# A change to a kernel

A Trainium2 kernel in Tile for eight cores. Each change is traced through the code before it is run; then its result is given, and at the end why.

## The inputs

From the reference program:

~~~python
kernel_name = 'mk_seq_postln_d1_jaxref_r4_55e439'
~~~

The reference program's inputs, by name, type and shape, before any split over the cores:

~~~text
L0_attn_x: bfloat16 [2, 2048, 256]
L0_attn_Wq: bfloat16 [1024, 256]
L0_attn_Wk: bfloat16 [1024, 256]
L0_attn_Wv: bfloat16 [256, 256]
L0_attn_Wdl: bfloat16 [192, 256]
L0_attn_Wdt: bfloat16 [16, 256]
L0_attn_Wout: bfloat16 [256, 256]
L0_attn_A_log: bfloat16 [16]
L0_attn_dt_bias: bfloat16 [16]
L0_attn_Lp: bfloat16 [16, 12]
L0_attn_ln_g: bfloat16 [256]
L0_attn_ln_b: bfloat16 [256]
L0_ffn_wf: bfloat16 [256, 256]
L0_ffn_uf: bfloat16 [256, 256]
L0_ffn_bf: bfloat16 [256]
L0_ffn_wi: bfloat16 [256, 256]
L0_ffn_ui: bfloat16 [256, 256]
L0_ffn_bi: bfloat16 [256]
L0_ffn_wc: bfloat16 [256, 256]
L0_ffn_uc: bfloat16 [256, 256]
L0_ffn_bc: bfloat16 [256]
L0_ffn_wo: bfloat16 [256, 256]
L0_ffn_uo: bfloat16 [256, 256]
L0_ffn_bo: bfloat16 [256]
L0_ffn_in_c: bfloat16 [256]
~~~

## The kernel

This version passes the check below.

~~~python
import ml_dtypes
import numpy as np
import concourse.bass as bass
from concourse import mybir
from concourse.kernels.custom_comms.mesh import tile_mesh_allgather_device
from concourse.libnrt import PhysicalAddress, get_dma_mask_from_physical
from concourse.libnrt_rust import logical_to_physical_core_id
BF = mybir.dt.bfloat16
F32 = mybir.dt.float32
AF = mybir.ActivationFunctionType
ALU = mybir.AluOpType
GROUPS = [list(range(8))]
NODES = [32, 16, 8, 4, 2, 1]
KOFF = [0, 32, 48, 56, 60, 62]
def input_shard_spec():
    return {"L0_attn_x": (None, ("core_a", "core_b", "hbm"), None)}
def core_address(logical, arm):
    return PhysicalAddress.from_phys(logical_to_physical_core_id(logical, arm.node_id_4), node_id=arm.node_id_4)
def _const_table():
    tau = np.arange(128)
    ident = np.eye(128, dtype=np.float32)
    mr = np.zeros((128, 64), np.float32)
    ml = np.zeros((128, 64), np.float32)
    for l in range(1, 7):
        for t in range(128):
            k = KOFF[l - 1] + ((t % 64) >> l)
            if t & (1 << (l - 1)):
                mr[t, k] = 1.0
            else:
                ml[t, k] = 1.0
    id64 = (np.arange(64)[None, :] == (tau % 64)[:, None]).astype(np.float32)
    deltas = []
    for l in range(1, 8):
        half = 1 << (l - 1)
        d = np.zeros((128, 128), np.float32)
        for t in range(128):
            m = ((t >> l) << l) + half
            if t & half:
                d[m : t + 1, t] = 1.0
            else:
                d[t + 1 : m, t] = 1.0
        deltas.append(d)
    deltas.append((tau[:, None] <= tau[None, :]).astype(np.float32))
    deltas.append((tau[:, None] > tau[None, :]).astype(np.float32))
    deltas.append(np.ones((128, 128), np.float32))
    return np.concatenate([ident, mr, ml, id64] + deltas, axis=1).astype(ml_dtypes.bfloat16)
SOURCES = [[0, 2, 4, 6], [0, 1, 4, 5], [0, 1, 2, 3]]
def _rank_table():
    tab = np.zeros((8, 20), np.float32)
    for p in range(8):
        tab[p, 0:8] = np.arange(8) < p
        for l, srcs in enumerate(SOURCES):
            for j, r in enumerate(srcs):
                tab[p, 8 + 4 * l + j] = 0.0 if r < p and (r >> l) == (p >> l) ^ 1 else -30000.0
    return tab
def kernel(tc, ins, outs):
    nc = tc.nc
    out = outs[0]
    I = {k[3:]: v for k, v in ins.items()}
    pid = nc.sync.partition_id()
    ctab = nc.inline_tensor(_const_table(), name="ctab")
    rtab = nc.inline_tensor(_rank_table(), name="rtab")
    NCT = 128 + 64 * 3 + 1280
    with (
        tc.sbuf_pool(name="sb", bufs=1) as sb,
        tc.sbuf_pool(name="wk", bufs=2) as wk,
        tc.psum_pool(name="pa", bufs=4) as pap,
        tc.psum_pool(name="pb", bufs=4) as pbp,
    ):
        def pm():
            return pap.tile([128, 512], F32, name="ma", tag="a")
        def pf():
            return pbp.tile([128, 512], F32, name="mb", tag="b")
        def pta():
            return pap.tile([128, 1024], BF, name="ta", tag="a")
        def ptb():
            return pbp.tile([128, 1024], BF, name="tb", tag="b")
        x_nat = sb.tile([128, 4, 256], BF, name="x_nat")
        ct = sb.tile([128, NCT], BF, name="ct")
        xT = sb.tile([128, 2, 512], BF, name="xT")
        wdT = sb.tile([128, 2, 208], BF, name="wdT")
        wvT = sb.tile([128, 2, 256], BF, name="wvT")
        wkT = sb.tile([128, 2, 1024], BF, name="wkT")
        wqT = sb.tile([128, 2, 1024], BF, name="wqT")
        woT = sb.tile([128, 2, 256], BF, name="woT")
        fT = sb.tile([128, 8, 2, 256], BF, name="fT")
        wdt_n = sb.tile([16, 256], BF, name="wdt_n")
        wdl_n = sb.tile([96, 2, 256], BF, name="wdl_n")
        bc_small = sb.tile([128, 16 + 16 + 192], BF, name="bc_small")
        gb = sb.tile([128, 2, 256], BF, name="gb")
        rm = sb.tile([128, 20], F32, name="rm")
        suf = sb.tile([128, 8, 16], F32, name="suf")
        nc.vector.memzero(suf[:, 7, :])
        vec = sb.tile([8, 128], BF, name="vec")
        bo = sb.tile([128, 256], BF, name="bo")
        nc.gpsimd.memzero(bo[:])
        nc.scalar.dma_start(out=x_nat[:], in_=I["attn_x"][:, :, :].rearrange("b (c p) d -> p (b c) d", p=128))
        nc.scalar.dma_start(out=wdt_n[:], in_=I["attn_Wdt"][:, :])
        nc.scalar.dma_start(out=wdl_n[:], in_=I["attn_Wdl"][:, :].rearrange("(o p) d -> p o d", p=96))
        nc.sync.dma_start(out=ct[:, 0:128], in_=ctab[:, 0:128])
        nc.sync.dma_start_transpose(out=wkT[:], in_=I["attn_Wk"][:, :])
        nc.sync.dma_start_transpose(out=wvT[:], in_=I["attn_Wv"][:, :])
        nc.sync.dma_start_transpose(out=wqT[:], in_=I["attn_Wq"][:, :])
        nc.sync.dma_start(out=ct[:, 128:], in_=ctab[:, 128:])
        nc.sync.dma_start(out=rm[:], in_=rtab[bass.ds(pid, 1), :].squeeze(0).partition_broadcast(128))
        nc.scalar.dma_start(out=bc_small[:, 0:16], in_=I["attn_A_log"][:].partition_broadcast(128))
        nc.scalar.dma_start(out=bc_small[:, 16:32], in_=I["attn_dt_bias"][:].partition_broadcast(128))
        nc.scalar.dma_start(out=bc_small[:, 32:224], in_=I["attn_Lp"][:, :].flatten().partition_broadcast(128))
        for i, nm in enumerate(["ffn_bf", "ffn_bi", "ffn_bc", "ffn_in_c"]):
            nc.gpsimd.dma_start(out=vec[2 * i : 2 * i + 2, :], in_=I[nm][:].rearrange("(k p) -> k p", p=128))
        nc.gpsimd.dma_start(out=bo[0:1, :], in_=I["ffn_bo"][:].unsqueeze(0))
        nc.gpsimd.dma_start(out=gb[:, 0, :], in_=I["attn_ln_g"][:].partition_broadcast(128))
        nc.gpsimd.dma_start(out=gb[:, 1, :], in_=I["attn_ln_b"][:].partition_broadcast(128))
        ident = ct[:, 0:128]
        mr = ct[:, 128:192]
        ml = ct[:, 192:256]
        id64 = ct[:, 256:320]
        def delta(i):
            return ct[:, 320 + 128 * i : 448 + 128 * i]
        ones1 = sb.tile([128, 128], BF, name="ones1")
        nc.gpsimd.memset(ones1[:], 1.0)
        warm = sb.tile([128, 512], BF, name="warm")
        nc.vector.memzero(warm[:])
        pw = pm()
        for i in range(7):
            nc.tensor.matmul(pw[:], lhsT=warm[:, 0:128], rhs=warm[:], start=True, stop=True)
        mrx = sb.tile([128, 64, 16], BF, name="mrx")
        mlx = sb.tile([128, 64, 16], BF, name="mlx")
        nc.gpsimd.tensor_copy(out=mlx[:], in_=ml.unsqueeze(2).broadcast_to([128, 64, 16]))
        nc.gpsimd.tensor_copy(out=mrx[:], in_=mr.unsqueeze(2).broadcast_to([128, 64, 16]))
        s7 = sb.tile([128, 4, 8, 2, 16], BF, name="s7")
        s8 = sb.tile([128, 2, 8, 2, 16], BF, name="s8")
        sl = sb.tile([128, 2, 3, 8, 2, 16], BF, name="sl")
        nc.vector.memzero(s7[:])
        nc.vector.memzero(s8[:])
        nc.vector.memzero(sl[:])
        mhalf = sb.tile([128, 4], F32, name="mhalf")
        nc.vector.memset(mhalf[:], -0.5)
        xr = sb.tile([128, 2, 2, 64, 16], BF, name="xr")
        xl = sb.tile([128, 2, 2, 64, 16], BF, name="xl")
        nc.vector.memzero(xr[:, :, :, 63, :])
        nc.vector.memzero(xl[:, :, :, 63, :])
        w = sb.tile([128, 4, 2, 512], BF, name="w")
        y0 = sb.tile([128, 4, 256], BF, name="y0")
        y7 = sb.tile([128, 4, 256], BF, name="y7")
        y8 = sb.tile([128, 2, 256], BF, name="y8")
        y9 = sb.tile([128, 4, 3, 256], BF, name="y9")
        nc.vector.memzero(y7[0:64])
        def ord5(ap):
            return ap.rearrange("p t (c two b q) -> p t b two c q", b=2, two=2, c=2)
        def hv(ap):
            return ap.rearrange("p (q two d) -> p two q d", two=2, d=16)
        zdt = sb.tile([128, 1, 64], F32, name="zdt")
        zl = sb.tile([128, 12, 64], F32, name="zl")
        dtp = sb.tile([128, 64], F32, name="dtp")
        sp = sb.tile([128, 12, 64], BF, name="sp")
        g = sb.tile([128, 64], F32, name="g")
        gs = sb.tile([128, 2, 64], BF, name="gs")
        e = sb.tile([128, 10, 64], BF, name="e")
        a = sb.tile([128, 8, 64], BF, name="a")
        send = sb.tile([128, 288], BF, name="send")
        xrT = sb.tile([128, 4, 8, 128], BF, name="xrT")
        xlT = sb.tile([128, 4, 8, 128], BF, name="xlT")
        ev, av = ord5(e[:]), ord5(a[:])
        def build(eng, dst, src, mk, c):
            for l in range(6):
                n, k0 = NODES[l], KOFF[l]
                eng.tensor_mul(
                    out=dst[:, c, :, k0 : k0 + n, :],
                    in0=src[:, l, c * 32 : c * 32 + 32].rearrange("p (two u) -> p two u", two=2).unsqueeze(2).broadcast_to([128, 2, n, 16]),
                    in1=mk[:, k0 : k0 + n, :].unsqueeze(1).broadcast_to([128, 2, n, 16]))
        def masks(c, b, src, dst, eng):
            t = ptb()
            for pr in range(8):
                nc.tensor.transpose(t[:, pr * 128 : pr * 128 + 128], src[:, c, :, :, b * 8 + pr].rearrange("p two k -> p (two k)"), ident)
            o = dst[:, 2 * b + c].rearrange("p a b -> p (a b)")
            if eng is nc.scalar:
                return nc.scalar.copy(out=o, in_=t[:])
            return eng.tensor_copy(out=o, in_=t[:])
        with tc.manual_schedule(engines={mybir.EngineType.PE, mybir.EngineType.Pool}):
            dg = sb.tile([128, 64, 64], BF, name="dg")
            qT = sb.tile([128, 8, 512], BF, name="qT")
            kT = sb.tile([128, 8, 512], BF, name="kT")
            kn = sb.tile([128, 4, 1024], BF, name="kn")
            v = sb.tile([128, 4, 256], BF, name="v")
            v9 = sb.tile([128, 4, 256], BF, name="v9")
            v8 = sb.tile([128, 2, 256], BF, name="v8")
            v7 = sb.tile([64, 4, 256], BF, name="v7")
            every = sb.tile([128, 8, 288], BF, name="every")
            av9 = sb.tile([128, 3, 4, 16], BF, name="av9")
            xb = sb.tile([128, 4, 256], F32, name="xb")
            def diag(c):
                nc.gpsimd.tensor_mul(
                    out=dg[:, c * 32 : c * 32 + 32, :],
                    in0=id64.unsqueeze(1).broadcast_to([128, 32, 64]),
                    in1=sp[:, 0, c * 32 : c * 32 + 32].unsqueeze(2).broadcast_to([128, 32, 64]))
            def vscale(eng, dst, bc, typ, ps=slice(0, 128)):
                n = ps.stop - ps.start
                eng.tensor_mul(out=hv(dst), in0=hv(v[ps, bc, :]), in1=ev[ps, typ, bc // 2, :, bc % 2].unsqueeze(3).broadcast_to([n, 2, 8, 16]))
            def ktp(pr):
                p = pm()
                for dk in range(2):
                    nc.tensor.matmul(p[:], lhsT=wkT[:, dk, pr * 128 : pr * 128 + 128], rhs=xT[:, dk, :], start=dk == 0, stop=dk == 1)
                if pr in (2, 3, 4, 5):
                    nc.vector.tensor_copy(out=kT[:, pr, :], in_=p[:])
                else:
                    nc.scalar.copy(out=kT[:, pr, :], in_=p[:])
            def qtp(pr):
                p = pm()
                for dk in range(2):
                    nc.tensor.matmul(p[:], lhsT=wqT[:, dk, pr * 128 : pr * 128 + 128], rhs=xT[:, dk, :], start=dk == 0, stop=dk == 1)
                nc.scalar.activation(out=qT[:, pr, :], in_=p[:], func=AF.Copy, scale=0.125)
            t = ptb()
            for dk in range(2):
                for bc in range(4):
                    nc.tensor.transpose(t[:, dk * 512 + bc * 128 : dk * 512 + bc * 128 + 128], x_nat[:, bc, dk * 128 : dk * 128 + 128], ident)
            nc.vector.tensor_copy(out=xT[:].rearrange("p a b -> p (a b)"), in_=t[:])
            t = ptb()
            for dk in range(2):
                nc.tensor.transpose(t[:, dk * 208 : dk * 208 + 16], wdt_n[:, dk * 128 : dk * 128 + 128], ident[0:16, 0:16])
                for o in range(2):
                    nc.tensor.transpose(t[:, dk * 208 + 16 + o * 96 : dk * 208 + 112 + o * 96], wdl_n[:, o, dk * 128 : dk * 128 + 128], ident[0:96, 0:96])
            nc.vector.tensor_copy(out=wdT[:].rearrange("p a b -> p (a b)"), in_=t[:, 0:416])
            aexp = sb.tile([128, 16], F32, name="aexp")
            nc.scalar.activation(out=aexp[:], in_=bc_small[:, 0:16], func=AF.Exp)
            junk = sb.tile([128, 2], F32, name="junk")
            nc.scalar.activation(out=junk[:, 0:1], in_=aexp[:, 0:1], func=AF.Softplus)
            aneg = sb.tile([128, 2, 2, 2, 8], F32, name="aneg")
            for b in range(2):
                nc.vector.tensor_scalar_mul(out=aneg[:, :, :, b, :], in0=aexp[:].rearrange("p (q two) -> p two q", two=2).unsqueeze(1).broadcast_to([128, 2, 2, 8]), scalar1=-1.0)
            zv = ord5(zl[:])
            zd = ord5(zdt[:])
            ps4 = []
            for bc in range(4):
                b, c = bc // 2, bc % 2
                p = pf()
                ps4.append(p)
                for dk in range(2):
                    nc.tensor.matmul(p[:, 0:208], lhsT=xT[:, dk, bc * 128 : bc * 128 + 128], rhs=wdT[:, dk, :], start=dk == 0, stop=dk == 1)
                nc.vector.tensor_add(out=zd[:, 0, b, :, c, :], in0=p[:, 0:16].rearrange("p (q two) -> p two q", two=2), in1=bc_small[:, 16:32].rearrange("p (q two) -> p two q", two=2))
            nc.scalar.activation(out=dtp[:], in_=zdt[:, 0, :], func=AF.Softplus)
            for bc in range(4):
                b, c = bc // 2, bc % 2
                nc.vector.tensor_mul(
                    out=zv[:, 0:12, b, :, c, :].rearrange("p l two q -> p two q l"),
                    in0=ps4[bc][:, 16:208].rearrange("p (q two l) -> p two q l", two=2, l=12),
                    in1=bc_small[:, 32:224].rearrange("p (q two l) -> p two q l", two=2, l=12))
            nc.vector.tensor_mul(out=g[:], in0=dtp[:], in1=aneg[:].rearrange("p c t b q -> p (c t b q)"))
            nc.vector.tensor_copy(out=gs[:, 0], in_=g[:])
            nc.vector.tensor_sub(out=gs[:, 1], in0=g[:], in1=gs[:, 0])
            nc.scalar.activation(out=sp[:].rearrange("p a b -> p (a b)"), in_=zl[:].rearrange("p a b -> p (a b)"), func=AF.Softplus)
            nc.scalar.activation(out=junk[:, 1:2], in_=sp[:, 11, 63:64], func=AF.Exp)
            diag(0)
            for pr in range(7):
                ktp(pr)
            pe0 = pf()
            pe1 = pf()
            for l in range(7):
                o = pe0[:, l * 64 : l * 64 + 64]
                for hl in range(2):
                    nc.tensor.matmul(o, lhsT=delta(l), rhs=gs[:, hl], start=hl == 0, stop=hl == 1)
            for c, dm in ((1, 7), (0, 8)):
                o = pe0[:, 448:512].rearrange("p (c r) -> p c r", c=2)[:, c]
                for hl in range(2):
                    nc.tensor.matmul(o, lhsT=delta(dm), rhs=gs[:, hl].rearrange("p (c r) -> p c r", c=2)[:, c], start=hl == 0, stop=hl == 1)
            for ti, dm, c_in, c_out in ((0, 7, 0, 1), (1, 8, 1, 0)):
                o = pe1[:, ti * 64 : ti * 64 + 64]
                for hl in range(2):
                    nc.tensor.matmul(o, lhsT=delta(dm), rhs=gs[:, hl], start=hl == 0, stop=False)
                o2 = o.rearrange("p (c r) -> p c r", c=2)[:, c_out]
                for hl in range(2):
                    nc.tensor.matmul(o2, lhsT=delta(9), rhs=gs[:, hl].rearrange("p (c r) -> p c r", c=2)[:, c_in], start=False, stop=hl == 1)
            o = pe1[:, 128:160]
            for c in range(2):
                for hl in range(2):
                    nc.tensor.matmul(o, lhsT=delta(9), rhs=gs[:, hl].rearrange("p (c r) -> p c r", c=2)[:, c], start=c == 0 and hl == 0, stop=c == 1 and hl == 1)
            nc.scalar.activation(out=e[:, 0:8, :].rearrange("p a b -> p (a b)"), in_=pe0[:], func=AF.Exp)
            nc.scalar.activation(out=e[:, 8:10, :].rearrange("p a b -> p (a b)"), in_=pe1[:, 0:128], func=AF.Exp)
            ktp(7)
            nc.vector.tensor_mul(out=a[:], in0=sp[:, 1:9, :], in1=e[:, 0:8, :])
            build(nc.vector, xl, e, mlx, 0)
            build(nc.vector, xr, a, mrx, 0)
            for bc in range(4):
                p = pm()
                for dk in range(2):
                    nc.tensor.matmul(p[:, 0:256], lhsT=xT[:, dk, bc * 128 : bc * 128 + 128], rhs=wvT[:, dk, :], start=dk == 0, stop=dk == 1)
                nc.scalar.copy(out=v[:, bc, :], in_=p[:, 0:256])
            for b in range(2):
                vscale(nc.gpsimd, v8[:, b, :], 2 * b, 7)
            for bc in range(4):
                vscale(nc.gpsimd, v7[:, bc, :], bc, 6, slice(0, 64))
            for bc in range(4):
                t = pta()
                for pr in range(8):
                    nc.tensor.transpose(t[:, pr * 128 : pr * 128 + 128], kT[:, pr, bc * 128 : bc * 128 + 128], ident)
                if bc % 2:
                    nc.vector.tensor_copy(out=kn[:, bc, :], in_=t[:])
                else:
                    nc.scalar.copy(out=kn[:, bc, :], in_=t[:])
            for bc in range(4):
                vscale(nc.vector, v9[:, bc, :], bc, 9)
            for h2 in range(2):
                ps = slice(64 * h2, 64 * h2 + 64)
                nc.vector.tensor_copy(out=send[ps, 256:272], in_=pe1[ps, 128 + 16 * h2 : 144 + 16 * h2])
                nc.vector.tensor_sub(out=send[ps, 272:288], in0=pe1[ps, 128 + 16 * h2 : 144 + 16 * h2], in1=send[ps, 256:272])
            for pr in range(4):
                qtp(pr)
            for b in range(2):
                masks(0, b, xl, xlT, nc.vector)
            p9 = pf()
            for b in range(2):
                for pr in range(8):
                    for c in range(2):
                        bc = 2 * b + c
                        nc.tensor.matmul(p9[:, b * 256 + pr * 32 : b * 256 + pr * 32 + 32], lhsT=kn[:, bc, pr * 128 : pr * 128 + 128], rhs=v9[:, bc, pr * 32 : pr * 32 + 32], start=c == 0, stop=c == 1)
            for h2 in range(2):
                ps = slice(64 * h2, 64 * h2 + 64)
                nc.vector.tensor_copy(out=send[ps, 0:256].rearrange("p (d q) -> p q d", d=16), in_=p9[ps, :].rearrange("p (q two d) -> p two q d", two=2, d=16)[:, h2])
            tile_mesh_allgather_device(tc, every[:], send[:], "R p f -> S p R f", replica_groups=GROUPS)
            nc.sync.dma_start_transpose(out=woT[:], in_=I["attn_Wout"][:, :])
            for i, nm in enumerate(["wf", "wi", "wc", "wo", "uf", "ui", "uc", "uo"]):
                nc.sync.dma_start_transpose(out=fT[:, i, :, :], in_=I["ffn_" + nm][:, :])
            build(nc.gpsimd, xl, e, mlx, 1)
            diag(1)
            nc.gpsimd.tensor_add(out=xb[:], in0=x_nat[:], in1=gb[:, 1, :].unsqueeze(1).broadcast_to([128, 4, 256]))
            for b in range(2):
                masks(0, b, xr, xrT, nc.vector if b else nc.scalar)
            for pr in range(4, 8):
                qtp(pr)
            build(nc.vector, xr, a, mrx, 1)
            yas = [sb.tile([128, 2, 7, 256], BF, name="ya%d" % c) for c in range(2)]
            for c in range(2):
                nc.gpsimd.memzero(yas[c][:])
            def tiles(bc, pool=False):
                b, c = bc // 2, bc % 2
                sco = [pm(), pm()]
                for pr in range(8):
                    for blk in range(2):
                        op = slice(64 * blk, 64 * blk + 64)
                        tk = slice(bc * 128 + blk * 64, bc * 128 + blk * 64 + 64)
                        for par in range(2):
                            rp = slice(64 * par, 64 * par + 64)
                            nc.tensor.matmul(sco[par][op, pr * 64 : pr * 64 + 64], lhsT=kT[rp, pr, tk], rhs=qT[rp, pr, tk], start=True, stop=True)
                msk = [pm(), pm()]
                for pr in range(8):
                    for blk in range(2):
                        op = slice(64 * blk, 64 * blk + 64)
                        tb = slice(blk * 64, blk * 64 + 64)
                        for par in range(2):
                            rp = slice(64 * par, 64 * par + 64)
                            nc.tensor.matmul(msk[par][op, pr * 64 : pr * 64 + 64], lhsT=xlT[rp, bc, pr, tb], rhs=xrT[rp, bc, pr, tb], start=pr == 0, stop=False, skip_group_check=True)
                sc = []
                for par in range(2):
                    d0 = c * 32 + par * 16 + b * 8
                    nc.tensor.matmul(msk[par][:], lhsT=ident, rhs=dg[:, d0 : d0 + 8, :], start=False, stop=True, skip_group_check=True)
                    sc.append(wk.tile([128, 512], BF, name="sc"))
                    nc.scalar.copy(out=sc[par][:], in_=sco[par][:])
                yield
                nc.vector.tensor_mul(out=w[:, bc, 0, :], in0=msk[0][:], in1=sc[0][:])
                yield
                if pool:
                    mk = wk.tile([128, 512], BF, name="mk")
                    nc.scalar.copy(out=mk[:], in_=msk[1][:])
                    yield
                    nc.gpsimd.tensor_mul(out=w[:, bc, 1, :], in0=mk[:], in1=sc[1][:])
                else:
                    nc.vector.tensor_mul(out=w[:, bc, 1, :], in0=msk[1][:], in1=sc[1][:])
            def values(bc):
                pv = [pm(), pm()]
                for h in range(16):
                    for blk in range(2):
                        op = slice(64 * blk, 64 * blk + 64)
                        nc.tensor.matmul(pv[blk][op, h * 16 : h * 16 + 16], lhsT=w[op, bc, h % 2, (h // 2) * 64 : (h // 2) * 64 + 64], rhs=v[op, bc, h * 16 : h * 16 + 16], start=True, stop=True)
                for blk in range(2):
                    op = slice(64 * blk, 64 * blk + 64)
                    nc.scalar.copy(out=y0[op, bc, :], in_=pv[blk][op, 0:256])
            def level78(bc):
                q7 = pf()
                for pr in range(8):
                    nc.tensor.matmul(q7[64:128, pr * 32 : pr * 32 + 32], lhsT=qT[:, pr, bc * 128 + 64 : bc * 128 + 128], rhs=s7[:, bc, pr].rearrange("p a b -> p (a b)"), start=True, stop=True)
                nc.vector.tensor_mul(
                    out=hv(y7[64:128, bc, :]),
                    in0=hv(q7[64:128, 0:256]),
                    in1=av[64:128, 6, bc // 2, :, bc % 2].unsqueeze(3).broadcast_to([64, 2, 8, 16]))
                if bc % 2 == 1:
                    yield
                    b = bc // 2
                    q8 = pf()
                    for pr in range(8):
                        nc.tensor.matmul(q8[:, pr * 32 : pr * 32 + 32], lhsT=qT[:, pr, bc * 128 : bc * 128 + 128], rhs=s8[:, b, pr].rearrange("p a b -> p (a b)"), start=True, stop=True)
                    nc.vector.tensor_mul(
                        out=hv(y8[:, b, :]),
                        in0=hv(q8[:, 0:256]),
                        in1=av[:, 7, b, :, 1].unsqueeze(3).broadcast_to([128, 2, 8, 16]))
            x2 = sb.tile([128, 4, 256], BF, name="x2")
            x2T = sb.tile([128, 2, 512], BF, name="x2T")
            def stats(src, r):
                st = wk.tile([128, 6], F32, name="st")
                nc.vector.bn_stats(out=st[:], in_=src)
                yield
                mv = wk.tile([128, 2], F32, name="mv")
                nc.vector.bn_aggr(out=mv[:], in_=st[:])
                yield
                rs = wk.tile([128, 1], F32, name="rs")
                nc.vector.tensor_scalar_add(out=rs[:], in0=mv[:, 1:2], scalar1=1e-5)
                nc.gpsimd.tensor_tensor(out=rs[:], in0=rs[:], in1=mhalf[:, 0:1], op=ALU.pow)
                r[:] = [mv, rs]
            def finish(bc):
                b = bc // 2
                for hh in range(2):
                    p = pf()
                    pl = p[:, 0:384].rearrange("p (l q x) -> p l q x", l=3, q=4)
                    for pr in range(4):
                        nc.tensor.matmul(pl[:, :, pr, :], lhsT=qT[:, hh * 4 + pr, bc * 128 : bc * 128 + 128], rhs=sl[:, b, :, hh * 4 + pr].rearrange("p l a b -> p l (a b)"), start=True, stop=True)
                    nc.vector.tensor_mul(
                        out=y9[:, bc, :, hh * 128 : hh * 128 + 128].rearrange("p l (g d) -> p l g d", d=16),
                        in0=p[:, 0:384].rearrange("p (l g d) -> p l g d", l=3, d=16),
                        in1=av9[:, :, bc, hh * 8 : hh * 8 + 8].unsqueeze(3).broadcast_to([128, 3, 8, 16]))
                    yield
                srcs = [y0[:, bc], y7[:, bc]] + ([y8[:, b]] if bc % 2 else []) + [y9[:, bc, l] for l in range(3)]
                p = pf()
                for hf in range(2):
                    for i, s in enumerate(srcs):
                        nc.tensor.matmul(p[:, hf * 128 : hf * 128 + 128], lhsT=s[:, hf * 128 : hf * 128 + 128], rhs=ident, start=i == 0, stop=i == len(srcs) - 1)
                yT = wk.tile([128, 256], BF, name="yT")
                nc.scalar.copy(out=yT[:], in_=p[:, 0:256])
                yield
                po = pf()
                for hf in range(2):
                    nc.tensor.matmul(po[:, 0:256], lhsT=yT[:, hf * 128 : hf * 128 + 128], rhs=woT[:, hf, :], start=hf == 0, stop=False)
                nc.tensor.matmul(po[:, 0:256], lhsT=ident, rhs=x_nat[:, bc, :], start=False, stop=True)
                o = wk.tile([128, 256], F32, name="o")
                yield
                r = []
                yield from stats(po[:, 0:256], r)
                yield
                mv, rs = r
                nc.vector.scalar_tensor_tensor(out=o[:], in0=po[:, 0:256], scalar=mv[:, 0:1], in1=gb[:, 0, :], op0=ALU.subtract, op1=ALU.mult)
                yield
                nc.vector.scalar_tensor_tensor(out=o[:], in0=o[:], scalar=rs[:], in1=xb[:, bc, :], op0=ALU.mult, op1=ALU.add)
                yield
                yield from stats(o[:], r)
                yield
                mv, rs = r
                if bc % 2:
                    nc.vector.tensor_scalar(out=x2[:, bc, :], in0=o[:], scalar1=mv[:, 0:1], scalar2=rs[:], op0=ALU.subtract, op1=ALU.mult)
                else:
                    nm = wk.tile([128, 1], F32, name="nm")
                    nc.vector.scalar_tensor_tensor(out=nm[:], in0=mv[:, 0:1], scalar=-1.0, in1=rs[:], op0=ALU.mult, op1=ALU.mult)
                    nc.scalar.activation(out=x2[:, bc, :], in_=o[:], func=AF.Identity, scale=rs[:], bias=nm[:])
                yield
                t = ptb()
                for dk in range(2):
                    nc.tensor.transpose(t[:, dk * 128 : dk * 128 + 128], x2[:, bc, dk * 128 : dk * 128 + 128], ident)
                yield
                nc.scalar.activation(out=x2T[:, :, bc * 128 : bc * 128 + 128], in_=t[:, 0:256].rearrange("p (a b) -> p a b", a=2), func=AF.Copy)
            c1 = sb.tile([128, 2, 2, 128], BF, name="c1")
            c2 = sb.tile([128, 2, 2, 128], BF, name="c2")
            yo = sb.tile([128, 2, 2, 256], BF, name="yo")
            def ffn_step(c, step):
                tk = (2 * step + c) * 128
                pg = [pm(), pm()]
                bias = b6 if step else b60
                nc.tensor.matmul(pg[0][:], lhsT=ident, rhs=bias[:, 0:4].unsqueeze(2).broadcast_to([128, 4, 128]), start=True, stop=False, skip_group_check=True)
                nc.tensor.matmul(pg[1][:, 0:256], lhsT=ident, rhs=bias[:, 4:6].unsqueeze(2).broadcast_to([128, 2, 128]), start=True, stop=False, skip_group_check=True)
                def part(w0, rhs, last):
                    for q in range(3):
                        for mo in range(2):
                            c0 = (q % 2) * 256 + mo * 128
                            for k in range(2):
                                nc.tensor.matmul(pg[q // 2][:, c0 : c0 + 128], lhsT=fT[:, w0 + q, k, mo * 128 : mo * 128 + 128], rhs=rhs[:, k], start=False, stop=last and k == 1, skip_group_check=True)
                yield
                if step:
                    part(4, c1[:, c], False)
                    yield
                part(0, x2T[:, :, tk : tk + 128], True)
                yield
                fi = wk.tile([128, 2, 256], BF, name="fi")
                gg = wk.tile([128, 256], BF, name="gg")
                nc.scalar.activation(out=fi[:].rearrange("p a b -> p (a b)"), in_=pg[0][:], func=AF.Sigmoid)
                nc.scalar.activation(out=gg[:], in_=pg[1][:, 0:256], func=AF.Tanh)
                yield
                ig = wk.tile([128, 256], BF, name="ig")
                fc = wk.tile([128, 256], BF, name="fc")
                prev = c1[:, c] if step else c0b[:]
                nc.vector.tensor_mul(out=fc[:], in0=fi[:, 0, :], in1=prev.rearrange("p a b -> p (a b)"))
                yield
                nc.vector.tensor_mul(out=ig[:], in0=fi[:, 1, :], in1=gg[:])
                yield
                nc.vector.tensor_add(out=(c2 if step else c1)[:, c].rearrange("p a b -> p (a b)"), in0=ig[:], in1=fc[:])
            def ffn_out(c):
                os = [pf()[:, 0:256] for b in range(2)]
                for b in range(2):
                    bc = 2 * b + c
                    nc.tensor.matmul(os[b], lhsT=ones1[:], rhs=bo[:], start=True, stop=False)
                    for dk in range(2):
                        nc.tensor.matmul(os[b], lhsT=x2T[:, dk, bc * 128 : bc * 128 + 128], rhs=fT[:, 3, dk, :], start=False, stop=False)
                yield
                for b in range(2):
                    for mk in range(2):
                        nc.tensor.matmul(os[b], lhsT=c2[:, c, mk, :], rhs=fT[:, 7, mk, :], start=False, stop=mk == 1)
                yield
                hh = [wk.tile([128, 256], BF, name="hh") for b in range(2)]
                for b in range(2):
                    nc.scalar.activation(out=hh[b][:], in_=os[b], func=AF.Tanh)
                    yield
                r = [[], []]
                g = [stats(hh[b][:], r[b]) for b in range(2)]
                add = lambda b: nc.vector.tensor_add(out=hh[b][:], in0=hh[b][:], in1=x2[:, 2 * b + c, :])
                add(0)
                nx(g[0])
                add(1)
                nx(g[0])
                nx(g[0])
                nx(g[1])
                nx(g[1])
                nx(g[1])
                for b in range(2):
                    yield
                    mv, rs = r[b]
                    nc.vector.tensor_scalar(out=yo[:, c, b, :], in0=hh[b][:], scalar1=mv[:, 0:1], scalar2=rs[:], op0=ALU.subtract, op1=ALU.mult)
            ov = out[:, :, :].rearrange("b (r c p) d -> p r b c d", r=8, c=2, p=128)
            def store(c):
                ya = yas[c]
                for arm in tc.SwitchCoreId([mybir.EngineType.Pool, mybir.EngineType.SP]):
                    rank = arm.logical % 8
                    node = arm.logical - rank
                    root = core_address(node, arm)
                    if rank:
                        for b in range(2):
                            cc.remote_dma(
                                ya[:, b, rank - 1, :], yo[:, c, b, :], remote_sem=cc.sems[2 * c + b],
                                pid=root.pnc, routing_id=root.rid, dma_engine_mask=get_dma_mask_from_physical(arm.pa.phys, root.phys))
                    else:
                        n = sum(bin(get_dma_mask_from_physical(core_address(node + r, arm).phys, root.phys)).count("1") for r in range(1, 8))
                        cc.wait_entry_barrier(synchronizes=[ya[:]])
                        for b in range(2):
                            nc.sync.dma_start(out=ov[:, 0, b, c, :], in_=yo[:, c, b, :])
                        for b in range(2):
                            cc.wait_inc(cc.sems[2 * c + b], n, acquire=[ya[:, b]])
                            nc.sync.dma_start(out=ov[:, 1:8, b, c, :], in_=ya[:, b])
            f = [finish(bc) for bc in range(4)]
            def nx(gen, n=1):
                for i in range(n):
                    next(gen, None)
            def s7_mm(b):
                p = pf()
                for c in range(2):
                    bc = 2 * b + c
                    for pr in range(8):
                        nc.tensor.matmul(p[:, c * 256 + pr * 32 : c * 256 + pr * 32 + 32], lhsT=kn[0:64, bc, pr * 128 : pr * 128 + 128], rhs=v7[:, bc, pr * 32 : pr * 32 + 32], start=True, stop=True)
                return p
            def s7_out(b, p):
                for h2 in range(2):
                    ps = slice(64 * h2, 64 * h2 + 64)
                    nc.vector.tensor_copy(out=s7[ps, 2 * b : 2 * b + 2, :, h2, :].rearrange("p a q d -> p (a q) d"), in_=p[ps, :].rearrange("p (q two d) -> p two q d", two=2, d=16)[:, h2])
            def s8_all():
                p = pf()
                for b in range(2):
                    for pr in range(8):
                        nc.tensor.matmul(p[:, b * 256 + pr * 32 : b * 256 + pr * 32 + 32], lhsT=kn[:, 2 * b, pr * 128 : pr * 128 + 128], rhs=v8[:, b, pr * 32 : pr * 32 + 32], start=True, stop=True)
                for h2 in range(2):
                    ps = slice(64 * h2, 64 * h2 + 64)
                    nc.scalar.copy(out=s8[ps, :, :, h2, :].rearrange("p a q d -> p (a q) d"), in_=p[ps, :].rearrange("p (q two d) -> p two q d", two=2, d=16)[:, h2])
            tot = sb.tile([128, 8, 16], F32, name="tot")
            exx = sb.tile([128, 12, 16], F32, name="exx")
            cf = sb.tile([128, 12, 16], BF, name="cf")
            ts = sb.tile([128, 12, 256], BF, name="ts")
            def exponents():
                nc.vector.tensor_add(out=tot[:], in0=every[:, :, 256:272], in1=every[:, :, 272:288])
                nc.vector.tensor_mul(out=suf[:, 0:7, :], in0=tot[:, 1:8, :], in1=rm[:, 1:8].unsqueeze(2).broadcast_to([128, 7, 16]))
                for n in (1, 2, 4):
                    g8 = suf[:].rearrange("p (k two n) q -> p k two n q", two=2, n=n)
                    nc.vector.tensor_add(out=g8[:, :, 0], in0=g8[:, :, 0], in1=g8[:, :, 1, 0:1].broadcast_to([128, 4 // n, n, 16]))
                picks = [lambda t: t.rearrange("p (k two) q -> p k two q", two=2)[:, :, 0],
                         lambda t: t.rearrange("p (h two k) q -> p h two k q", h=2, two=2)[:, :, 0],
                         lambda t: t[:, 0:4]]
                for l in range(3):
                    split = (lambda t: t.rearrange("p (h k) q -> p h k q", h=2)) if l == 1 else (lambda t: t)
                    off = split(rm[:, 8 + 4 * l : 12 + 4 * l].unsqueeze(2))
                    src = picks[l](suf[:])
                    nc.vector.tensor_add(out=split(exx[:, 4 * l : 4 * l + 4]), in0=src, in1=off.broadcast_to(list(src.shape)))
            def scaled_states():
                for l in (2, 1, 0):
                    for h in range(2):
                        r0 = 4 * l + 2 * h
                        ra, rb = SOURCES[l][2 * h : 2 * h + 2]
                        nc.vector.tensor_mul(
                            out=ts[:, r0 : r0 + 2, :].rearrange("p r (d q) -> p r d q", d=16),
                            in0=every[:, ra : rb + 1 : rb - ra, 0:256].rearrange("p r (d q) -> p r d q", d=16),
                            in1=cf[:, r0 : r0 + 2].unsqueeze(2).broadcast_to([128, 2, 16, 16]))
            def combine(l):
                p = pf()
                for j in range(4):
                    nc.tensor.matmul(p[:, 0:256], lhsT=ident, rhs=ts[:, 4 * l + j, :], start=j == 0, stop=j == 3)
                for h2 in range(2):
                    ps = slice(64 * h2, 64 * h2 + 64)
                    src = p[ps, 0:256].rearrange("p (d b q) -> p b q d", d=16, b=2)
                    nc.scalar.copy(out=sl[ps, :, l, :, h2, :], in_=src)
            with tc.manual_schedule(engines={mybir.EngineType.PE, mybir.EngineType.Pool, mybir.EngineType.DVE, mybir.EngineType.Activation}):
                for b in range(2):
                    s7_out(b, s7_mm(b))
                exponents()
                s8_all()
                nx(tiles(0), 3)
                masks(1, 0, xr, xrT, nc.scalar)
                nc.scalar.activation(out=cf[:], in_=exx[:], func=AF.Exp)
                masks(1, 1, xr, xrT, nc.scalar)
                scaled_states()
                nx(tiles(2), 3)
                combine(2)
                combine(1)
                values(0)
                combine(0)
                nx(level78(0))
                for bc in range(4):
                    b, c = bc // 2, bc % 2
                    nc.vector.tensor_mul(
                        out=av9[:, :, bc, :].rearrange("p l (q two) -> p l two q", two=2),
                        in0=ord5(sp[:])[:, 9:12, b, :, c, :],
                        in1=ev[:, 8, b, :, c, :].unsqueeze(1).broadcast_to([128, 3, 2, 8]))
                masks(1, 0, xl, xlT, nc.scalar)
                nx(f[0], 2)
                masks(1, 1, xl, xlT, nc.scalar)
                nx(level78(2))
                values(2)
                nx(f[0])
                nc.scalar.activation(out=junk[:, 0:1], in_=y0[:, 2, 0:1], func=AF.Sigmoid)
                nx(f[2], 2)
            def bias0():
                p = pf()
                for q in range(3):
                    for mo in range(2):
                        for k in range(2):
                            nc.tensor.matmul(p[:, q * 2 + mo : q * 2 + mo + 1], lhsT=fT[:, 4 + q, k, mo * 128 : mo * 128 + 128], rhs=vecT[:, 6 + k : 7 + k], start=k == 0, stop=k == 1)
                nc.vector.tensor_add(out=b60[:], in0=p[:, 0:6], in1=b6[:, 0:6])
            vecT = sb.tile([128, 8], BF, name="vecT")
            b6 = vecT
            c0b = sb.tile([128, 2, 128], BF, name="c0b")
            b60 = sb.tile([128, 6], BF, name="b60")
            def vectors():
                t = ptb()
                nc.tensor.transpose(t[:, 0:8], vec[:], ident[0:8, 0:8])
                nc.scalar.copy(out=vecT[:], in_=t[:, 0:8])
                nc.gpsimd.tensor_copy(out=c0b[:], in_=vecT[:, 6:8].unsqueeze(2).broadcast_to([128, 2, 128]))
            tg = {bc: tiles(bc, True) for bc in (1, 3)}
            lg = {bc: level78(bc) for bc in (1, 3)}
            ctx = tc.collective(replica_groups=GROUPS, shared_outs=[y[:] for y in yas], sems=4)
            f00, f01, f10, f11 = ffn_step(0, 0), ffn_step(0, 1), ffn_step(1, 0), ffn_step(1, 1)
            with tc.manual_schedule(engines={mybir.EngineType.PE, mybir.EngineType.Pool, mybir.EngineType.DVE, mybir.EngineType.Activation}):
                vectors()
                nx(f[0])
                nx(tg[1])
                nx(f[0], 4)
                nx(tg[1])
                nx(tg[1])
                nx(f[2])
                nx(tg[1])
                nx(f[0])
                nx(f[1])
                nx(f[0])
                nx(f[1])
                nx(f[0])
                nx(lg[1])
                nx(f[0])
                nx(lg[1])
                nx(f[2])
                values(1)
                bias0()
                nx(tg[3])
                nx(f[0])
                nx(f[2], 4)
                nx(tg[3], 3)
                nx(f[1])
                nx(f[3], 2)
                nx(f[2])
                nx(f[0], 2)
                nx(f[1])
                nx(f[1])
                nx(lg[3], 2)
                values(3)
                nx(f[1])
                nx(f[2])
                nx(f[1])
                nx(f[2])
                nx(f[1])
                nx(f[2])
                nx(f00, 3)
                nx(f[1], 2)
                nx(f[3])
                nx(f[2])
                nx(f[1])
                nx(f01)
                nx(f[3])
                nx(f00)
                nx(f[1])
                nx(f00, 2)
                nx(f[2], 2)
                nx(f[3])
                nx(f01)
                nx(f[3], 2)
                nx(f[1])
                nx(f[3])
                nx(f01)
                nx(f[1], 2)
                nx(f10)
                nx(f01)
                nx(f10)
                cc = ctx.__enter__()
                nx(f[3])
                nx(f01)
                nx(f[3])
                nx(f01)
                nx(f[3], 2)
                nx(f01)
                nx(f10)
                o0, o1 = ffn_out(0), ffn_out(1)
                nx(o0)
                nx(f11)
                nx(o0)
                nx(f10, 2)
                nx(f[3])
                nx(f10)
                nx(f[3])
                nx(f11)
                nx(o0)
                nx(f[3])
                nx(o0)
                nx(f11)
                nx(o0)
                nx(o1)
                nx(o0)
                nx(f11, 4)
                nx(o0)
                store(0)
                nx(o1, 6)
                store(1)
            ctx.__exit__(None, None, None)
~~~

## The check

Each version is built for the chip and then run in the instruction-level simulator with its race detector on. The run must end, and the outputs must be finite and agree with the reference within bounds. A version can fail by a data race, a semaphore race, a deadlock, NaN or inf, wrong values, a read of memory that it has not written, or a refusal by the build. The simulator fills memory that was never written with NaN and refuses most reads of bytes that still belong to an earlier tile. Tile gives a tile its slot at its first write; tiles of one tag take their slots in the order in which the code first writes them, while other ready work may be reordered; a deadlock over slots is found when the kernel is built.

## Change 1, to the kernel above

~~~diff
--- before.py
+++ after.py
@@ -621,12 +621,9 @@
                         in1=ev[:, 8, b, :, c, :].unsqueeze(1).broadcast_to([128, 3, 2, 8]))
                 masks(1, 0, xl, xlT, nc.scalar)
                 nx(f[0], 2)
-                masks(1, 1, xl, xlT, nc.scalar)
+                nx(f[2], 2)
                 nx(level78(2))
                 values(2)
-                nx(f[0])
-                nc.scalar.activation(out=junk[:, 0:1], in_=y0[:, 2, 0:1], func=AF.Sigmoid)
-                nx(f[2], 2)
             def bias0():
                 p = pf()
                 for q in range(3):
@@ -648,43 +645,49 @@
             ctx = tc.collective(replica_groups=GROUPS, shared_outs=[y[:] for y in yas], sems=4)
             f00, f01, f10, f11 = ffn_step(0, 0), ffn_step(0, 1), ffn_step(1, 0), ffn_step(1, 1)
             with tc.manual_schedule(engines={mybir.EngineType.PE, mybir.EngineType.Pool, mybir.EngineType.DVE, mybir.EngineType.Activation}):
+                nx(tg[1])
+                nx(f[0])
+                nx(tg[1], 2)
+                nx(f[2])
+                masks(1, 1, xl, xlT, nc.scalar)
+                nx(f[1], 2)
                 vectors()
                 nx(f[0])
-                nx(tg[1])
-                nx(f[0], 4)
-                nx(tg[1])
-                nx(tg[1])
-                nx(f[2])
-                nx(tg[1])
-                nx(f[0])
-                nx(f[1])
-                nx(f[0])
-                nx(f[1])
-                nx(f[0])
                 nx(lg[1])
                 nx(f[0])
                 nx(lg[1])
                 nx(f[2])
                 values(1)
+                nx(f[0])
+                nx(f[2])
+                nx(f[0])
+                nx(f[2])
+                nx(f[0])
+                nx(f[2])
+                nx(tg[3])
+                nx(f[2])
+                nx(f[0])
+                nx(f[1])
+                nx(f[0])
+                nx(tg[3], 3)
+                nx(f[0], 2)
+                nx(f[3], 2)
+                nx(f[2])
                 bias0()
-                nx(tg[3])
-                nx(f[0])
-                nx(f[2], 4)
-                nx(tg[3], 3)
-                nx(f[1])
-                nx(f[3], 2)
-                nx(f[2])
+                nx(f[0])
+                nx(lg[3])
+                nx(f[2])
+                nx(f[1])
+                nx(lg[3])
+                nx(f[1])
+                nx(f[2])
+                nx(f[1])
+                nx(f[2])
+                nx(f[1])
                 nx(f[0], 2)
-                nx(f[1])
-                nx(f[1])
-                nx(lg[3], 2)
                 values(3)
                 nx(f[1])
-                nx(f[2])
-                nx(f[1])
-                nx(f[2])
-                nx(f[1])
-                nx(f[2])
+                nc.scalar.activation(out=junk[:, 0:1], in_=y0[:, 2, 0:1], func=AF.Sigmoid)
                 nx(f00, 3)
                 nx(f[1], 2)
                 nx(f[3])
@@ -695,23 +698,23 @@
                 nx(f00)
                 nx(f[1])
                 nx(f00, 2)
+                nx(f10)
                 nx(f[2], 2)
                 nx(f[3])
                 nx(f01)
+                nx(f[1])
                 nx(f[3], 2)
-                nx(f[1])
+                nx(f[1], 2)
                 nx(f[3])
                 nx(f01)
-                nx(f[1], 2)
-                nx(f10)
                 nx(f01)
                 nx(f10)
                 cc = ctx.__enter__()
-                nx(f[3])
+                nx(f[3], 2)
                 nx(f01)
                 nx(f[3])
                 nx(f01)
-                nx(f[3], 2)
+                nx(f[3])
                 nx(f01)
                 nx(f10)
                 o0, o1 = ffn_out(0), ffn_out(1)
~~~

### Trace

1. The diff, hunk by hunk.
- Hunk 1, first scheduled block: `masks(1, 1, xl, xlT, nc.scalar)` leaves (tag "b", `xlT[:, 3]`). `nx(f[2], 2)` moves ahead of `level78(2)`. One `nx(f[0])` and the Sigmoid into `junk` leave.
- Hunk 2, second block: calls on `tg[1]`, `tg[3]`, `f[0..3]` and `lg[3]` are reordered around `vectors`, `values(1)`, `bias0` and `values(3)`. `masks(1, 1, ...)` and the Sigmoid reappear. Buffers touched include `w`, `y0`, `y7`, `y8`, `y9`, tags "a" and "b" (4 slots each), and the `wk` tags `sc`, `mk`, `yT`, `o`, `st`, `mv`, `rs` (2 slots each).
- Hunk 3: the first `nx(f10)` moves earlier, `nx(f[1])` is split differently around `nx(f[3], 2)`, and `nx(f[3])` is regrouped after `ctx.__enter__()`.
No shape, semaphore or collective line changes.

2. Generator lengths. `tiles(bc)` with `pool` false has three segments: the matmuls with the `sc` copies, the `w[:, bc, 0, :]` product, the `w[:, bc, 1, :]` product. With `pool=True` it has four: matmuls and `sc`; `w[:, bc, 0, :]`; `nc.scalar.copy(out=mk[:], in_=msk[1][:])` followed by `yield`; then `nc.gpsimd.tensor_mul(out=w[:, bc, 1, :], in0=mk[:], in1=sc[1][:])`. `finish` has 15: two y9 halves, yT, po, three of statistics, two `o` updates, three of statistics, x2, transpose, x2T. `level78(bc)` has two for odd `bc`.

3. Moved masks. Does `xlT[:, 3]` exist before its reader? `masks(1, 1, ...)` writes `dst[:, 2 * b + c]`, which is index 3. The readers are `tiles(3)`'s matmuls with `xlT[rp, 3, pr, tb]`, first issued at `nx(tg[3])` after `values(1)`. The masks call stands before `vectors()`. `tiles(1)` needs index 1, written by the retained `masks(1, 0, xl, ...)`. This closes.

4. `f[2]` ahead of `level78(2)`. Its first two segments read `qT`, `sl` and `av9` and write `y9[:, 2]`. `combine(0)` and the `av9` loop come before. Segment 3, which reads `y0[:, 2]` and `y7[:, 2]`, comes in the second block, after `level78(2)` and `values(2)`. Closed. The moved Sigmoid reads `y0[:, 2, 0:1]`, written long before by `values(2)`.

5. Counting `tg`. `tg = {bc: tiles(bc, True) for bc in (1, 3)}` is untouched, so each needs four calls. Before the change `tg[1]` received four single calls, and `tg[3]` received 1 + 3.
After the change the added lines are `nx(tg[1])` and `nx(tg[1], 2)`. The four old `tg[1]` calls are all among the removed lines. Is there another call further on? The unchanged lines between hunks 2 and 3 hold only `f[2]`, `f[1]`, `f01` and `f[3]` calls, and the rest of the block has none. So `tg[1]` gets three calls.
The first gives the matmuls, the second `w[:, 1, 0, :]`, the third the copy into `mk`, stopping at its `yield`. The fourth segment never runs, so the Pool product into `w[:, 1, 1, :]` is never traced. `tg[3]` still gets 1 + 3 = 4.

6. Does anything else write `w[:, 1, 1, :]`? The tile `w` is `sb.tile([128, 4, 2, 512], BF, name="w")`. No memzero names it: the memzeros cover `bo`, `suf`, `warm`, `s7`, `s8`, `sl`, the `xr`/`xl` pads, `y7[0:64]` and `yas`. Its only writers are the products in `tiles`, with index `bc`. Trips `bc` 0, 2 and 3 write their own halves; for `bc` 1 only half 0 is written.
The reader is `values(1)`: `lhsT=w[op, bc, h % 2, (h // 2) * 64 : (h // 2) * 64 + 64]`. At h = 0 it takes half 0, which is written. At h = 1 it takes `w[0:64, 1, 1, 0:64]`, never written; h = 15 takes columns 448:512 of the same half. Eight heads times two blocks, sixteen matmuls, read unwritten bytes.
The simulator fills such bytes with NaN. If that read were let through, the contraction would carry them into `pv`, then `y0[:, 1, :]`, and `f[1]`'s third segment would spread them. This suspicion does not close.

7. Does a build deadlock come earlier? Tag "a": `tiles(1)` fills four slots, and `sco` and `msk[0]` are read by the second call, `msk[1]` by the third. All four are therefore free before `values(1)` asks for two. `tiles(3)` and `values(3)` follow the same pattern. `f00` takes two and `f01` two; `f10` starts after `f00`'s third segment has read its pair. No cycle here.

8. Tag "b" and `wk`. `po` of `f[0]` lives through segment 8, as does that of `f[2]`; the other users (`q7`, `q8`, masks, `vectors`, y9 halves) are drained within their own call, so four slots suffice. `yT`: `f[1]`'s third segment comes after `f[0]` and `f[2]` reach segment 4. `o`: `f[1]` first writes at segment 8, after `f[0]`'s segment 13 released one. `mv` and `rs`: `f[0]`'s second pair comes after its first pair's last reads (segments 8 and 9); `f[1]`'s pair comes at its segments 6 and 7, after `f[0]`'s segment 13. `sc` and `mk` of `tiles(1)` lose a reader, which only frees their slots sooner. No cycle found.

9. Remaining order. Final counts for `f[0]` to `f[3]` are all 15. `f00` begins after `f[0]` reaches 15; `f01`'s third segment after `f[2]` reaches 15; `f10`'s second after `f[1]` reaches 15. Besides `ident`, `f10`'s early first segment reads only `b60`, written by `bias0()` before it. `lg[1]` and `lg[3]` both get two calls before `f[1]` and `f[3]` reach segment 3. These close.

10. Weighing. The missing fourth call to `tg[1]` is certain on every schedule and every core, and no earlier build obstacle was found. The first bad event is the read by `values(1)` of the unwritten half `w[:, 1, 1, :]`; NaN would be its consequence if that read were let through. If the simulator notices only the value, the report would be NaN instead. The forecast is a read of memory never written.

Verdict before the run: it reads memory that it has not written, or goes out of bounds (chance of passing: 2 in 100).

### Result

The version read memory that it had not written, or went out of bounds.

~~~text
concourse.bass_interp.WorkerFailure: Worker process crashed during simulation: 1 (exit code 1), 2 (exit code 1), 3 (exit code 1), 4 (exit code 1), 5 (exit code 1), 6 (exit code 1), 7 (exit code 1), 8 (exit code 1)
Worker 1 raised RuntimeError: Attempt to read data for sbuf tensor w_174 (id: 33) accessed memory that's uninitialized
(The other workers' errors are in this exception's `raised`, and on stderr.)
~~~

## Trying a fix

Step 5 already found the fault: `tg[1]` has four segments but gets three calls, so the Pool product never runs. The message's `w_174`, "uninitialized", is the tile `w`, whose half `w[:, 1, 1, :]` `values(1)` reads. The repair restores the fourth call before `values(1)`; `nx(tg[1], 2)` becomes `nx(tg[1], 3)`.

~~~diff
--- before.py
+++ after.py
@@ -648,5 +648,5 @@
                 nx(tg[1])
                 nx(f[0])
-                nx(tg[1], 2)
+                nx(tg[1], 3)
                 nx(f[2])
                 masks(1, 1, xl, xlT, nc.scalar)
~~~

The fourth segment now multiplies `mk` by `sc[1]` before `values(1)` reads the half. Its inputs are written earlier, and it takes no new tile. Recounted, `f[0]` to `f[3]` reach 15, `f00` and `f10` 6, `f01` 7, and `tg[3]` 4. The remaining risk is a slot deadlock that the fourth call brings, or an ordering fault that the first read hid; the recount of `mv`, `rs`, `o`, `yT` and the PSUM tags shows none, so a pass is likely. Chance of passing: 93 in 100.

The patched version passed the check.

The run confirms that with a fourth call on `tg[1]` the check passes, with no slot deadlock, and with no race hidden behind the first read. It does not show a chip, on which the patched version was not run. The patch cures the fault: the missing half is computed. It keeps the Pool path and the rest of the change, but no `f[2]` segment now stands between the `mk` copy and the Pool product, as one did originally. The printed code shows no other short count.

## Why change 1 failed

The deciding rule is the check's, that a version can fail by a read of memory that it has not written, here by the matmuls of `values(1)`; the count of segments comes from the code. Before the change, four single `nx(tg[1])` calls stood ahead of `values(1)`, so the segment after the `yield` in the `if pool:` branch, the third of the generator, was issued. By the code, a chip would multiply whatever bytes lay there into the odd heads of `y0[:, 1]`, so it would be harmed too (not run).

The trace in hindsight. The forecast was right. Step 5 decided it, and step 6 followed the missing half to `values(1)`; its sixteen matmuls recount correctly.

Step 7 names the second call of `tiles(1)` for the read of `sco`. The copies of `sco` into `sc` already stand in the first call, so those two slots are free sooner, and the step's conclusion is unchanged.

Step 8's list of the other tag "b" users is incomplete: `po` of `f[1]` and `f[3]`, the `t` that `finish` writes in segment 14 and reads in segment 15, and the `os` pair of `ffn_out` outlive the call that writes them. Its conclusion of no slot deadlock still stood. The first result settles the doubt in step 10: the read itself was refused, before any NaN was reported. That version was built and simulated, and the patched version ran to the end, which agrees with steps 7 and 8 finding no slot deadlock.

To carry over. When a change reorders `next` calls on generator-built kernel stages, count the calls per generator against its yields in the branch its arguments select, and check that the segment after the last `yield` still runs before its output is read.
